# A change to a kernel

A Trainium2 kernel in Tile for eight cores. Each change is traced through the code before it is run; then its result is given, and at the end why.

## The kernel

This version passes the check below.

~~~python
import concourse.bass as bass
import concourse.tile as tile
from concourse import mybir
from concourse.libnrt import logical_to_physical_core_id, PhysicalAddress
from concourse.replica_groups import get_dma_mask_from_physical
N_CORES = 8
BF = mybir.dt.bfloat16
F32 = mybir.dt.float32
ACT = mybir.ActivationFunctionType
ALU = mybir.AluOpType
EPS = 1e-5
NG = 4
PADW = 272
TAPS = 17
W8 = ("core_a", "core_b", "hbm")
def input_shard_spec():
    return {"x": (W8, None, None), "adj": (W8, None, None)}
def kernel(tc, ins, outs):
    nc = tc.nc
    out = outs[0]
    x, adj = ins["x"], ins["adj"]
    def inp(name):
        return ins["L0_gnn_" + name]
    def col(ap, t=None):
        if t is None:
            return ap[:].rearrange("(p o) -> p o", o=1)
        return ap[:].rearrange("(t p) -> p t", p=128)
    with (
        tc.sbuf_pool(name="const", bufs=1) as const,
        tc.sbuf_pool(name="work", bufs=2) as work,
        tc.psum_pool(name="trp", bufs=3) as trp,
        tc.psum_pool(name="mmp", bufs=5) as mmp,
    ):
        ident = const.tile([128, 128], BF, name="ident")
        hident = const.tile([128, 128], BF, name="hident")
        ones = const.tile([1, 128], BF, name="ones")
        x_nat = const.tile([128, NG, 2, 128], BF, name="x_nat")
        adj_nat = const.tile([128, NG, 2, 256], BF, name="adj_nat")
        w2n = const.tile([128, 128, TAPS], BF, name="w2n")
        w2s = const.tile([128, 128, TAPS], BF, name="w2s")
        w2t = const.tile([128, TAPS, 128], BF, name="w2t")
        wsm = const.tile([128, 2, 128], BF, name="wsm")
        wse = const.tile([3, 128], BF, name="wse")
        wsmt = const.tile([128, 3, 128], BF, name="wsmt")
        wih = const.tile([128, 3, 256], BF, name="wih")
        whh = const.tile([128, 3, 128], BF, name="whh")
        wiht = const.tile([128, 6, 128], BF, name="wiht")
        whht = const.tile([128, 3, 128], BF, name="whht")
        bn = const.tile([128, 4, 2], BF, name="bn")
        bsd = const.tile([128, 2], F32, name="bsd")
        bsc = const.tile([128, 2], F32, name="bsc")
        bsh = const.tile([128, 2], F32, name="bsh")
        bih = const.tile([128, 3], BF, name="bih")
        bhh = const.tile([128, 3], BF, name="bhh")
        brz = const.tile([128, 2], F32, name="brz")
        bhn = const.tile([128, 1], F32, name="bhn")
        bnn = const.tile([128, 1], F32, name="bnn")
        bms = const.tile([1, 131], BF, name="bms")
        h0 = const.tile([128, NG, PADW], BF, name="h0")
        h1 = const.tile([128, NG, PADW], BF, name="h1")
        recv = const.tile([128, N_CORES, NG, 256], BF, name="recv")
        def xh(g0):
            return x[g0:g0 + 2].rearrange("g (p c) d -> p g c d", c=2)
        def ah(g0):
            return adj[g0:g0 + 2].rearrange("g (p c) m -> p g c m", c=2)
        nc.sync.dma_start(x_nat[:, 0:2], xh(0))
        nc.scalar.dma_start(w2n[:], inp("conv2_w")[:])
        nc.sync.dma_start(x_nat[:, 2:4], xh(2))
        nc.sync.dma_start(wsm[:, 0], inp("conv1_w")[:].rearrange("o i k -> o (i k)"))
        nc.sync.dma_start(wsm[:, 1], inp("w_msg")[:])
        nc.sync.dma_start(wse[:], inp("w_se")[:])
        nc.scalar.dma_start(adj_nat[:, 0:2], ah(0))
        nc.scalar.dma_start(adj_nat[:, 2:4], ah(2))
        nc.sync.dma_start(wih[:], inp("w_ih")[:].rearrange("(t p) i -> p t i", p=128))
        nc.sync.dma_start(whh[:], inp("w_hh")[:].rearrange("(t p) i -> p t i", p=128))
        nc.gpsimd.memset(ident[:], 1.0)
        nc.gpsimd.affine_select(
            out=ident[:], in_=ident[:], pattern=[[-1, 128]], compare_op=ALU.is_equal,
            fill=0.0, base=0, channel_multiplier=1,
        )
        for k, nm in enumerate(("v", "g", "m", "b")):
            for j in (1, 0):
                nc.gpsimd.dma_start(bn[:, k, j:j + 1], col(inp("bn%d_%s" % (j + 1, nm))))
        nc.gpsimd.dma_start(bms[:, 0:128], inp("b_msg")[:].rearrange("(o d) -> o d", o=1))
        nc.gpsimd.dma_start(bms[:, 128:131], inp("b_se")[:].rearrange("(o d) -> o d", o=1))
        nc.gpsimd.dma_start(bih[:], col(inp("b_ih"), 3))
        nc.gpsimd.dma_start(bhh[:], col(inp("b_hh"), 3))
        nc.vector.memset(ones[:], 1.0)
        for t in (h0, h1):
            nc.vector.memset(t[:, :, 0:8], 0.0)
            nc.vector.memset(t[:, :, 264:272], 0.0)
        nc.scalar.mul(hident[:], ident[:], 0.5)
        def layer_norm(g0):
            st = work.tile([128, 4, 6], F32, name="st")
            mv = work.tile([128, 4, 2], F32, name="mv")
            sd = work.tile([128, 4], F32, name="sd")
            rs = work.tile([128, 4], F32, name="rs")
            hn = work.tile([128, 4, 128], BF, name="hn")
            xs = x_nat[:, g0:g0 + 2].rearrange("p g c d -> p (g c) d")
            for k in range(4):
                nc.vector.bn_stats(st[:, k], xs[:, k])
            for k in range(4):
                nc.vector.bn_aggr(mv[:, k], st[:, k])
            nc.vector.tensor_scalar(sd[:], mv[:, :, 1], EPS, None, ALU.add)
            nc.scalar.activation(sd[:], sd[:], ACT.Sqrt)
            nc.vector.reciprocal(rs[:], sd[:])
            for k in range(4):
                nc.vector.tensor_scalar(
                    hn[:, k], xs[:, k], mv[:, k, 0:1], rs[:, k:k + 1], ALU.subtract, ALU.mult
                )
            ps = trp.tile([128, 8, 128], BF, name="tr")
            for k in range(4):
                nc.tensor.transpose(ps[:, k], hn[:, k], ident[:])
            nc.scalar.activation(
                h0[:, g0:g0 + 2, 8:264].rearrange("d g (p c) -> d g c p", c=2),
                ps[:, 0:4].rearrange("d (g c) p -> d g c p", c=2), ACT.Relu,
            )
        layer_norm(0)
        nc.vector.tensor_scalar(bsd[:], bn[:, 0], EPS, None, ALU.add)
        nc.scalar.activation(bsd[:], bsd[:], ACT.Sqrt)
        nc.vector.reciprocal(bsc[:], bsd[:])
        nc.vector.tensor_tensor(bsc[:], bsc[:], bn[:, 1], ALU.mult)
        nc.vector.tensor_tensor(bsh[:], bsc[:], bn[:, 2], ALU.mult)
        nc.vector.tensor_tensor(bsh[:], bn[:, 3], bsh[:], ALU.subtract)
        nc.vector.tensor_scalar(w2s[:], w2n[:], bsc[:, 1:2], None, ALU.mult)
        ps = trp.tile([128, 8, 128], BF, name="tr")
        nc.tensor.transpose(ps[:, 0], wsm[:, 0], ident[:])
        nc.tensor.transpose(ps[:, 1], wsm[:, 1], ident[:])
        nc.tensor.transpose(ps[:, 2, 0:4][:, 0:3], wse[:], ident[0:3, 0:3])
        nc.scalar.copy(wsmt[:, 0:2], ps[:, 0:2])
        nc.scalar.copy(wsmt[:, 2, 0:3], ps[:, 2, 0:3])
        layer_norm(2)
        for k0, k1 in ((0, 6), (6, 12), (12, 17)):
            ps = trp.tile([128, 8, 128], BF, name="tr")
            for k in range(k0, k1):
                nc.tensor.transpose(ps[:, k - k0], w2s[:, :, k], ident[:])
            nc.any.tensor_copy(w2t[:, k0:k1], ps[:, 0:k1 - k0])
        def conv1(g0):
            ps = mmp.tile([128, 2, 256], F32, name="mm")
            nc.tensor.matmul(ps[:], wsmt[:, 0], h0[:, g0:g0 + 2, 8:264], start=True, stop=True)
            nc.scalar.activation(
                h1[:, g0:g0 + 2, 8:264], ps[:], ACT.Relu, bias=bsh[:, 0:1], scale=bsc[:, 0:1]
            )
        def chunk(t, g, c, pad=8):
            return t[:, g, pad:pad + 256].rearrange("d (p c) -> d c p", c=2)[:, c]
        sAB = [None, None]
        msg = [None, None]
        xn = [None, None]
        xc = [None, None]
        def structure(hf):
            g0 = 2 * hf
            ps = mmp.tile([128, 512], F32, name="mm")
            sps = ps[:, 0:12].rearrange("p (c g r) -> p c g r", c=2, g=2)
            for c in range(2):
                for g in range(2):
                    nc.tensor.matmul(sps[:, c, g], chunk(h0, g0 + g, c), wsmt[:, 2, 0:3],
                                     start=True, stop=False)
                    nc.tensor.matmul(sps[:, c, g], ones[:], bms[:, 128:131],
                                     start=False, stop=True)
            s = work.tile([128, 2, 2, 3], F32, name="s")
            nc.scalar.copy(s[:], sps)
            A = work.tile([128, 2, 2, 32], BF, name="A")
            B = work.tile([128, 2, 2, 32], BF, name="B")
            p = work.tile([128, 2, 2, 3], F32, name="p")
            q = work.tile([128, 2, 2], F32, name="q")
            e = nc.gpsimd
            e.memset(A[:], 0.0)
            e.memset(B[:], 0.0)
            e.memset(A[:, :, :, 12:14], -1.0)
            e.memset(B[:, :, :, 14:16], 1.0)
            e.tensor_copy(B[:, :, :, 0:3], s[:])
            e.tensor_copy(B[:, :, :, 6:9], s[:])
            e.tensor_tensor(B[:, :, :, 3:6], s[:], B[:, :, :, 0:3], ALU.subtract)
            e.tensor_copy(B[:, :, :, 9:12], B[:, :, :, 3:6])
            e.tensor_scalar(A[:, :, :, 0:3], B[:, :, :, 0:3], 2.0, None, ALU.mult)
            e.tensor_scalar(A[:, :, :, 3:6], B[:, :, :, 0:3], 2.0, None, ALU.mult)
            e.tensor_scalar(A[:, :, :, 6:9], B[:, :, :, 3:6], 2.0, None, ALU.mult)
            e.tensor_scalar(A[:, :, :, 9:12], B[:, :, :, 3:6], 2.0, None, ALU.mult)
            e.tensor_tensor(p[:], s[:], s[:], ALU.mult)
            e.tensor_tensor(q[:], p[:, :, :, 0], p[:, :, :, 1], ALU.add)
            e.tensor_tensor(q[:], q[:], p[:, :, :, 2], ALU.add)
            e.tensor_copy(B[:, :, :, 12], q[:])
            e.tensor_tensor(B[:, :, :, 13], q[:], B[:, :, :, 12], ALU.subtract)
            e.tensor_scalar(A[:, :, :, 14:16], B[:, :, :, 12:14], -1.0, None, ALU.mult)
            pt = trp.tile([128, 8, 128], BF, name="tr")
            for c in range(2):
                nc.tensor.transpose(pt[0:64, c], A[:, c].rearrange("p g r -> p (g r)"), ident[:])
                nc.tensor.transpose(pt[0:64, 2 + c], B[:, c].rearrange("p g r -> p (g r)"), ident[:])
            ab = work.tile([64, 2, 256], BF, name="ab")
            nc.scalar.copy(ab[:].rearrange("k t n -> k (t n)"),
                           pt[0:64, 0:4].rearrange("k t n -> k (t n)"))
            sAB[hf] = ab
        def messages(hf):
            g0 = 2 * hf
            ps = mmp.tile([128, 2, 2, 128], F32, name="mm")
            m = work.tile([128, 2, 2, 128], BF, name="msg")
            for g in range(2):
                for c in range(2):
                    nc.tensor.matmul(ps[:, g, c], chunk(h0, g0 + g, c), wsmt[:, 1],
                                     start=True, stop=False)
                    nc.tensor.matmul(ps[:, g, c], ones[:], bms[:, 0:128], start=False, stop=True)
            nc.scalar.activation(m[:], ps[:], ACT.Relu)
            msg[hf] = m
        def attend(hf):
            g0 = 2 * hf
            mk = trp.tile([128, 2, 2, 2, 128], BF, name="tr")
            for g in range(2):
                a = adj_nat[:, g0 + g].rearrange("p c (q k) -> p c k q", k=2)
                for mc in range(2):
                    for c in range(2):
                        nc.tensor.transpose(mk[:, g, mc, c], a[:, c, mc], ident[:])
            ab = sAB[hf]
            am = work.tile([128, 2, 2, 256], BF, name="am")
            nps = mmp.tile([128, 2, 256], F32, name="mm")
            dps = [mmp.tile([128, 2, 256], F32, name="mm") for _ in range(2)]
            for mc in range(2):
                for g in range(2):
                    r = slice(32 * g, 32 * g + 32)
                    nc.tensor.matmul(dps[g][:, mc], ab[r, 0, mc * 128:mc * 128 + 128], ab[r, 1],
                                     start=True, stop=True)
            for g in range(2):
                ex = work.tile([128, 2, 256], BF, name="ex")
                nc.scalar.activation(ex[:], dps[g][:], ACT.Exp)
                nc.vector.tensor_tensor(
                    am[:, g], ex[:], mk[:, g].rearrange("m a c p -> m a (c p)"), ALU.mult)
            for g in range(2):
                for mc in range(2):
                    nc.tensor.matmul(nps[:, g], msg[hf][:, g, mc], am[:, g, mc],
                                     start=mc == 0, stop=mc == 1)
            xn[hf] = work.tile([128, 2, 256], BF, name="xn")
            nc.vector.tensor_copy(xn[hf][:].rearrange("d g (p c) -> d g c p", c=2),
                                  nps[:].rearrange("d g (c p) -> d g c p", c=2))
        def conv2(hf):
            g0 = 2 * hf
            ps = mmp.tile([128, 2, 256], F32, name="mm")
            nc.tensor.matmul(ps[:], ident[:], h0[:, g0:g0 + 2, 8:264], start=True, stop=False)
            for k in range(TAPS):
                nc.tensor.matmul(ps[:], w2t[:, k], h1[:, g0:g0 + 2, k:k + 256],
                                 start=False, stop=k == TAPS - 1)
            xc[hf] = work.tile([128, 2, 256], BF, name="xc")
            nc.scalar.activation(xc[hf][:], ps[:], ACT.Relu, bias=bsh[:, 1:2])
        ob = [const.tile([128, 2, 256], BF, name="ob%d" % i) for i in range(2)]
        def gru(hf):
            g0 = 2 * hf
            hh = h0[:, g0:g0 + 2, 8:264]
            def gate(t):
                ps = mmp.tile([128, 2, 256], F32, name="mm")
                nc.tensor.matmul(ps[:], whht[:, t], hh, start=True, stop=False)
                nc.tensor.matmul(ps[:], wiht[:, 2 * t + 1], xn[hf][:], start=False, stop=False)
                nc.tensor.matmul(ps[:], wiht[:, 2 * t], xc[hf][:], start=False, stop=t < 2)
                return ps
            p2 = mmp.tile([128, 2, 256], F32, name="mm")
            nc.tensor.matmul(p2[:], whht[:, 2], hh, start=True, stop=True)
            rp = gate(0)
            tr = work.tile([128, 2, 256], BF, name="tr_")
            nc.scalar.activation(tr[:], rp[:], ACT.Tanh, bias=brz[:, 0:1], scale=0.5)
            zp = gate(1)
            np_ = gate(2)
            q = work.tile([128, 2, 256], BF, name="q_")
            nc.vector.scalar_tensor_tensor(q[:], p2[:], bhn[:], tr[:], ALU.add, ALU.mult)
            nc.tensor.matmul(np_[:], ident[:], q[:], start=False, stop=True)
            tz = work.tile([128, 2, 256], BF, name="tz")
            nc.scalar.activation(tz[:], zp[:], ACT.Tanh, bias=brz[:, 1:2], scale=0.5)
            nn = work.tile([128, 2, 256], BF, name="nn")
            nc.scalar.activation(nn[:], np_[:], ACT.Tanh, bias=bnn[:])
            d = work.tile([128, 2, 256], BF, name="d_")
            nc.vector.tensor_tensor(d[:], hh, nn[:], ALU.subtract)
            e = work.tile([128, 2, 256], BF, name="e_")
            nc.vector.scalar_tensor_tensor(e[:], tz[:], 1.0, d[:], ALU.add, ALU.mult)
            po = mmp.tile([128, 2, 2, 128], F32, name="mm")
            for g in range(2):
                for c in range(2):
                    nc.tensor.matmul(po[:, g, c], chunk(nn, g, c, 0), ident[:], start=True, stop=False)
                    nc.tensor.matmul(po[:, g, c], chunk(e, g, c, 0), hident[:], start=False, stop=True)
            nc.vector.tensor_tensor(ob[hf][:].rearrange("p g (c d) -> p g c d", c=2), po[:],
                                    x_nat[:, g0:g0 + 2], ALU.add)
        conv1(0)
        structure(0)
        conv1(2)
        structure(1)
        messages(0)
        messages(1)
        nc.gpsimd.tensor_scalar(whh[:, 2], whh[:, 2], 0.5, None, ALU.mult)
        ps = trp.tile([128, 8, 128], BF, name="tr")
        for t in range(3):
            for b in range(2):
                nc.tensor.transpose(ps[:, 2 * t + b], wih[:, t, b * 128:b * 128 + 128], ident[:])
        nc.any.tensor_copy(wiht[:], ps[:, 0:6])
        ps = trp.tile([128, 8, 128], BF, name="tr")
        for t in range(3):
            nc.tensor.transpose(ps[:, t], whh[:, t], ident[:])
        nc.any.tensor_copy(whht[:], ps[:, 0:3])
        nc.gpsimd.tensor_tensor(brz[:], bih[:, 0:2], bhh[:, 0:2], ALU.add)
        nc.gpsimd.tensor_scalar(brz[:], brz[:], 0.5, None, ALU.mult)
        nc.gpsimd.tensor_scalar(bhn[:], bhh[:, 2:3], 0.5, None, ALU.mult)
        nc.gpsimd.tensor_tensor(bnn[:], bih[:, 2:3], bhn[:], ALU.add)
        with tc.collective(replica_groups=[list(range(N_CORES))], shared_outs=[recv[:]], sems=2) as cc:
            def exchange(hf):
                for arm in tc.SwitchCoreId([mybir.EngineType.Pool, mybir.EngineType.SP]):
                    rank = arm.logical % N_CORES
                    base = arm.logical - rank
                    def phys(r):
                        return logical_to_physical_core_id(base + r, arm.node_id_4)
                    def mask(r):
                        return get_dma_mask_from_physical(phys(r), phys(0))
                    gs = slice(2 * hf, 2 * hf + 2)
                    if rank:
                        to = PhysicalAddress.from_phys(phys(0), node_id=arm.node_id_4)
                        assert to.rid == arm.pa.rid
                        cc.remote_dma(
                            recv[:, rank, gs], ob[hf][:], remote_sem=cc.sems[hf],
                            pid=to.pnc, routing_id=to.rid, dma_engine_mask=mask(rank),
                        )
                    else:
                        total = sum(bin(mask(r)).count("1") for r in range(1, N_CORES))
                        o = out[:].rearrange("(r g) (p c) d -> g p r (c d)", g=NG, c=2)
                        for g in range(2):
                            nc.sync.dma_start(o[2 * hf + g][:, 0], ob[hf][:, g])
                        cc.wait_entry_barrier(synchronizes=[recv[:, :, gs]])
                        cc.wait_inc(cc.sems[hf], total, acquire=[recv[:, :, gs]])
                        for g in range(2):
                            nc.sync.dma_start(o[2 * hf + g][:, 1:], recv[:, 1:, 2 * hf + g])
            conv2(0)
            attend(0)
            conv2(1)
            gru(0)
            exchange(0)
            attend(1)
            gru(1)
            exchange(1)
~~~

## The check

Each version is built for the chip and then run in the instruction-level simulator with its race detector on. The run must end, and the outputs must be finite and agree with the reference within bounds. A version can fail by a data race, a semaphore race, a deadlock, NaN or inf, wrong values, a read of memory that it has not written, or a refusal by the build. The simulator fills memory that was never written with NaN and refuses most reads of bytes that still belong to an earlier tile. Tile gives a tile its slot at its first write; tiles of one tag take their slots in the order in which the code first writes them, while other ready work may be reordered; a deadlock over slots is found when the kernel is built. The race detector takes semaphore waits and drains, with what follows from them, as order. Queue order serves between TensorE's matmuls and transposes, except in the row-tile case below; on another engine it does not order a compute instruction's write after an earlier compute instruction's read, whatever the distance. It also counts as data races, when nothing orders them, two engines on one PSUM bank and 32-partition quadrant, reads included; two matmuls from different row tiles of one tiling mode into one bank and quadrant; and two Pool instructions in which different Q7 cores both read or both write the same 16 partitions, the cores being counted from each operand's start partition. A wait on an engine's compute instruction covers its earlier compute instructions. Most reads of SBUF or PSUM bytes last written under another tensor's name are refused, padding included.

## Change 1, to the kernel above

~~~diff
--- before.py
+++ after.py
@@ -1,5 +1,3 @@
-import concourse.bass as bass
-import concourse.tile as tile
 from concourse import mybir
 from concourse.libnrt import logical_to_physical_core_id, PhysicalAddress
 from concourse.replica_groups import get_dma_mask_from_physical
@@ -12,6 +10,7 @@
 NG = 4
 PADW = 272
 TAPS = 17
+ZW = 32
 W8 = ("core_a", "core_b", "hbm")
 def input_shard_spec():
     return {"x": (W8, None, None), "adj": (W8, None, None)}
@@ -19,6 +18,7 @@
     nc = tc.nc
     out = outs[0]
     x, adj = ins["x"], ins["adj"]
+    PE, A, V, G, S = nc.tensor, nc.scalar, nc.vector, nc.gpsimd, nc.sync
     def inp(name):
         return ins["L0_gnn_" + name]
     def col(ap, t=None):
@@ -27,275 +27,329 @@
         return ap[:].rearrange("(t p) -> p t", p=128)
     with (
         tc.sbuf_pool(name="const", bufs=1) as const,
-        tc.sbuf_pool(name="work", bufs=2) as work,
-        tc.psum_pool(name="trp", bufs=3) as trp,
-        tc.psum_pool(name="mmp", bufs=5) as mmp,
+        tc.psum_pool(name="psum", bufs=8) as psum,
+        tc.manual_schedule(),
     ):
-        ident = const.tile([128, 128], BF, name="ident")
-        hident = const.tile([128, 128], BF, name="hident")
-        ones = const.tile([1, 128], BF, name="ones")
-        x_nat = const.tile([128, NG, 2, 128], BF, name="x_nat")
-        adj_nat = const.tile([128, NG, 2, 256], BF, name="adj_nat")
-        w2n = const.tile([128, 128, TAPS], BF, name="w2n")
-        w2s = const.tile([128, 128, TAPS], BF, name="w2s")
-        w2t = const.tile([128, TAPS, 128], BF, name="w2t")
-        wsm = const.tile([128, 2, 128], BF, name="wsm")
-        wse = const.tile([3, 128], BF, name="wse")
-        wsmt = const.tile([128, 3, 128], BF, name="wsmt")
-        wih = const.tile([128, 3, 256], BF, name="wih")
-        whh = const.tile([128, 3, 128], BF, name="whh")
-        wiht = const.tile([128, 6, 128], BF, name="wiht")
-        whht = const.tile([128, 3, 128], BF, name="whht")
-        bn = const.tile([128, 4, 2], BF, name="bn")
-        bsd = const.tile([128, 2], F32, name="bsd")
-        bsc = const.tile([128, 2], F32, name="bsc")
-        bsh = const.tile([128, 2], F32, name="bsh")
-        bih = const.tile([128, 3], BF, name="bih")
-        bhh = const.tile([128, 3], BF, name="bhh")
-        brz = const.tile([128, 2], F32, name="brz")
-        bhn = const.tile([128, 1], F32, name="bhn")
-        bnn = const.tile([128, 1], F32, name="bnn")
-        bms = const.tile([1, 131], BF, name="bms")
-        h0 = const.tile([128, NG, PADW], BF, name="h0")
-        h1 = const.tile([128, NG, PADW], BF, name="h1")
-        recv = const.tile([128, N_CORES, NG, 256], BF, name="recv")
+        def sb(shape, name, dt=BF):
+            return const.tile(shape, dt, name=name)
+        def bank(shape, dt=F32):
+            return psum.tile(shape, dt, name="bank", tag="bank")
+        ident = sb([128, 128], "ident")
+        e0 = sb([128, 128], "e0")
+        warm = sb([128, 512], "warm")
+        x_nat = sb([128, NG, 2, 128], "x_nat")
+        adj_nat = sb([128, NG, 2, 256], "adj_nat")
+        w2n = sb([128, 128, TAPS], "w2n")
+        w2s = sb([128, 128, TAPS], "w2s")
+        w2t = sb([128, TAPS, 128], "w2t")
+        wc1 = sb([128, 128], "wc1")
+        wmg = sb([128, 128], "wmg")
+        wse = sb([3, 128], "wse")
+        wc1t = sb([128, 128], "wc1t")
+        wmgt = sb([128, 128], "wmgt")
+        wset = sb([128, 2, 3], "wset")
+        wih = sb([128, 3, 256], "wih")
+        whh = sb([128, 3, 128], "whh")
+        wiht = sb([128, 6, 128], "wiht")
+        whht = sb([128, 3, 128], "whht")
+        bn = [sb([128, 4], "bnp%d" % i) for i in range(2)]
+        rsd = [sb([128, 1], "rsd%d" % i, F32) for i in range(2)]
+        bsc = [sb([128, 1], "bsc%d" % i, F32) for i in range(2)]
+        bsh = [sb([128, 1], "bsh%d" % i, F32) for i in range(2)]
+        bih = sb([128, 3], "bih")
+        bhh = sb([128, 3], "bhh")
+        brz = sb([128, 2], "brz", F32)
+        bhn = sb([128, 1], "bhn", F32)
+        bnn = sb([128, 1], "bnn", F32)
+        bms = sb([128, 131], "bms")
+        junk = sb([1, 8], "junk", F32)
+        h0 = sb([128, NG, PADW], "h0")
+        h1 = sb([128, NG, PADW], "h1")
+        hn = sb([128, NG, 2, 128], "hn")
+        Z = sb([128, 2, (NG + 1) * ZW], "Z")
+        sp = sb([128, 2, NG, 3], "sp", F32)
+        sq = sb([128, 2, NG], "sq", F32)
+        ab = sb([128, 2, 256], "ab")
+        recv = sb([128, N_CORES, NG, 256], "recv")
+        ob = sb([128, NG, 2, 128], "ob")
         def xh(g0):
             return x[g0:g0 + 2].rearrange("g (p c) d -> p g c d", c=2)
         def ah(g0):
             return adj[g0:g0 + 2].rearrange("g (p c) m -> p g c m", c=2)
-        nc.sync.dma_start(x_nat[:, 0:2], xh(0))
-        nc.scalar.dma_start(w2n[:], inp("conv2_w")[:])
-        nc.sync.dma_start(x_nat[:, 2:4], xh(2))
-        nc.sync.dma_start(wsm[:, 0], inp("conv1_w")[:].rearrange("o i k -> o (i k)"))
-        nc.sync.dma_start(wsm[:, 1], inp("w_msg")[:])
-        nc.sync.dma_start(wse[:], inp("w_se")[:])
-        nc.scalar.dma_start(adj_nat[:, 0:2], ah(0))
-        nc.scalar.dma_start(adj_nat[:, 2:4], ah(2))
-        nc.sync.dma_start(wih[:], inp("w_ih")[:].rearrange("(t p) i -> p t i", p=128))
-        nc.sync.dma_start(whh[:], inp("w_hh")[:].rearrange("(t p) i -> p t i", p=128))
-        nc.gpsimd.memset(ident[:], 1.0)
-        nc.gpsimd.affine_select(
+        w2d = inp("conv2_w")
+        S.dma_start(x_nat[:, 0:2], xh(0))
+        A.dma_start(wc1[:], inp("conv1_w")[:].rearrange("o i k -> o (i k)"))
+        S.dma_start(w2n[:, 0:64], w2d[:, 0:64])
+        A.dma_start(bn[1][:, 0:1], col(inp("bn2_v")))
+        S.dma_start(bn[1][:, 1:2], col(inp("bn2_g")))
+        A.dma_start(w2n[:, 64:128], w2d[:, 64:128])
+        S.dma_start(x_nat[:, 2:4], xh(2))
+        S.dma_start(wmg[:], inp("w_msg")[:])
+        S.dma_start(wse[:], inp("w_se")[:])
+        S.dma_start(adj_nat[:, 0:2], ah(0))
+        S.dma_start(adj_nat[:, 2:4], ah(2))
+        S.dma_start(wih[:], inp("w_ih")[:].rearrange("(t p) i -> p t i", p=128))
+        S.dma_start(whh[:], inp("w_hh")[:].rearrange("(t p) i -> p t i", p=128))
+        V.memset(warm[:], 0.0)
+        V.memset(junk[:], 0.0)
+        V.memset(ident[:], 1.0)
+        V.memset(e0[:], 0.0)
+        V.memset(e0[0:1, :], 1.0)
+        V.memset(bms[:], 0.0)
+        for t in (h0, h1):
+            V.memset(t[:, :, 0:8], 0.0)
+            V.memset(t[:, :, 264:272], 0.0)
+        V.memset(Z[:], 0.0)
+        zv = Z[:].rearrange("p c (g k) -> p c g k", k=ZW)[:, :, 0:NG]
+        V.memset(zv[:, :, :, 18:20], -1.0)
+        A.activation(junk[:], junk[:], ACT.Tanh)
+        for k, nm in enumerate("vgmb"):
+            G.dma_start(bn[0][:, k:k + 1], col(inp("bn1_" + nm)))
+        G.affine_select(
             out=ident[:], in_=ident[:], pattern=[[-1, 128]], compare_op=ALU.is_equal,
             fill=0.0, base=0, channel_multiplier=1,
         )
-        for k, nm in enumerate(("v", "g", "m", "b")):
-            for j in (1, 0):
-                nc.gpsimd.dma_start(bn[:, k, j:j + 1], col(inp("bn%d_%s" % (j + 1, nm))))
-        nc.gpsimd.dma_start(bms[:, 0:128], inp("b_msg")[:].rearrange("(o d) -> o d", o=1))
-        nc.gpsimd.dma_start(bms[:, 128:131], inp("b_se")[:].rearrange("(o d) -> o d", o=1))
-        nc.gpsimd.dma_start(bih[:], col(inp("b_ih"), 3))
-        nc.gpsimd.dma_start(bhh[:], col(inp("b_hh"), 3))
-        nc.vector.memset(ones[:], 1.0)
-        for t in (h0, h1):
-            nc.vector.memset(t[:, :, 0:8], 0.0)
-            nc.vector.memset(t[:, :, 264:272], 0.0)
-        nc.scalar.mul(hident[:], ident[:], 0.5)
-        def layer_norm(g0):
-            st = work.tile([128, 4, 6], F32, name="st")
-            mv = work.tile([128, 4, 2], F32, name="mv")
-            sd = work.tile([128, 4], F32, name="sd")
-            rs = work.tile([128, 4], F32, name="rs")
-            hn = work.tile([128, 4, 128], BF, name="hn")
-            xs = x_nat[:, g0:g0 + 2].rearrange("p g c d -> p (g c) d")
+        wps = bank([128, 512])
+        for _ in range(15):
+            PE.matmul(wps[:], warm[:, 0:128], warm[:], start=True, stop=True)
+        def ln_stats(hf):
+            st = sb([128, 4, 6], "st%d" % hf, F32)
+            mv = sb([128, 4, 2], "mv%d" % hf, F32)
+            xs = x_nat[:, 2 * hf:2 * hf + 2].rearrange("p g c d -> p (g c) d")
             for k in range(4):
-                nc.vector.bn_stats(st[:, k], xs[:, k])
+                V.bn_stats(st[:, k], xs[:, k])
             for k in range(4):
-                nc.vector.bn_aggr(mv[:, k], st[:, k])
-            nc.vector.tensor_scalar(sd[:], mv[:, :, 1], EPS, None, ALU.add)
-            nc.scalar.activation(sd[:], sd[:], ACT.Sqrt)
-            nc.vector.reciprocal(rs[:], sd[:])
-            for k in range(4):
-                nc.vector.tensor_scalar(
-                    hn[:, k], xs[:, k], mv[:, k, 0:1], rs[:, k:k + 1], ALU.subtract, ALU.mult
-                )
-            ps = trp.tile([128, 8, 128], BF, name="tr")
-            for k in range(4):
-                nc.tensor.transpose(ps[:, k], hn[:, k], ident[:])
-            nc.scalar.activation(
-                h0[:, g0:g0 + 2, 8:264].rearrange("d g (p c) -> d g c p", c=2),
-                ps[:, 0:4].rearrange("d (g c) p -> d g c p", c=2), ACT.Relu,
-            )
-        layer_norm(0)
-        nc.vector.tensor_scalar(bsd[:], bn[:, 0], EPS, None, ALU.add)
-        nc.scalar.activation(bsd[:], bsd[:], ACT.Sqrt)
-        nc.vector.reciprocal(bsc[:], bsd[:])
-        nc.vector.tensor_tensor(bsc[:], bsc[:], bn[:, 1], ALU.mult)
-        nc.vector.tensor_tensor(bsh[:], bsc[:], bn[:, 2], ALU.mult)
-        nc.vector.tensor_tensor(bsh[:], bn[:, 3], bsh[:], ALU.subtract)
-        nc.vector.tensor_scalar(w2s[:], w2n[:], bsc[:, 1:2], None, ALU.mult)
-        ps = trp.tile([128, 8, 128], BF, name="tr")
-        nc.tensor.transpose(ps[:, 0], wsm[:, 0], ident[:])
-        nc.tensor.transpose(ps[:, 1], wsm[:, 1], ident[:])
-        nc.tensor.transpose(ps[:, 2, 0:4][:, 0:3], wse[:], ident[0:3, 0:3])
-        nc.scalar.copy(wsmt[:, 0:2], ps[:, 0:2])
-        nc.scalar.copy(wsmt[:, 2, 0:3], ps[:, 2, 0:3])
-        layer_norm(2)
-        for k0, k1 in ((0, 6), (6, 12), (12, 17)):
-            ps = trp.tile([128, 8, 128], BF, name="tr")
+                V.bn_aggr(mv[:, k], st[:, k])
+            return mv
+        def ln_rstd(hf, mv):
+            rs = sb([128, 4], "rs%d" % hf, F32)
+            G.tensor_scalar(rs[:], mv[:, :, 1], EPS, -0.5, ALU.add, ALU.pow)
+            return rs
+        def ln_norm(hf, mv, rs, k):
+            V.tensor_scalar(hn[:, 2 * hf + k // 2, k % 2], x_nat[:, 2 * hf + k // 2, k % 2],
+                            mv[:, k, 0:1], rs[:, k:k + 1], ALU.subtract, ALU.mult)
+        def bn_rstd(i):
+            G.tensor_scalar(rsd[i][:], bn[i][:, 0:1], EPS, -0.5, ALU.add, ALU.pow)
+        def bn_scale(i):
+            V.tensor_tensor(bsc[i][:], rsd[i][:], bn[i][:, 1:2], ALU.mult)
+        def bn_shift(i):
+            tmp = sb([128, 1], "bnt%d" % i, F32)
+            V.tensor_tensor(tmp[:], bsc[i][:], bn[i][:, 2:3], ALU.mult)
+            V.tensor_tensor(bsh[i][:], bn[i][:, 3:4], tmp[:], ALU.subtract)
+        def h_tr(ps, g):
+            for c in range(2):
+                PE.transpose(ps[:, g % 2, c], hn[:, g, c], ident[:])
+        def h_relu(ps, g):
+            A.activation(h0[:, g, 8:264].rearrange("d (p c) -> d c p", c=2), ps[:, g % 2], ACT.Relu)
+        mv0 = ln_stats(0)
+        bn_rstd(1)
+        rs0 = ln_rstd(0, mv0)
+        G.dma_start(bms[0:1, 128:131], inp("b_se")[:].rearrange("(o d) -> o d", o=1))
+        G.dma_start(bms[0:1, 0:128], inp("b_msg")[:].rearrange("(o d) -> o d", o=1))
+        bn_scale(1)
+        for k in range(4):
+            ln_norm(0, mv0, rs0, k)
+        V.tensor_scalar(w2s[:, 0:64], w2n[:, 0:64], bsc[1][:], None, ALU.mult)
+        V.tensor_scalar(w2s[:, 64:128], w2n[:, 64:128], bsc[1][:], None, ALU.mult)
+        wt = bank([128, 4, 128], BF)
+        PE.transpose(wt[:, 0], wc1[:], ident[:])
+        V.tensor_copy(wc1t[:], wt[:, 0])
+        hps = bank([128, 2, 2, 128], BF)
+        h_tr(hps, 0)
+        h_relu(hps, 0)
+        h_tr(hps, 1)
+        h_relu(hps, 1)
+        bn_rstd(0)
+        for k, nm in ((2, "m"), (3, "b")):
+            G.dma_start(bn[1][:, k:k + 1], col(inp("bn2_" + nm)))
+        bn_scale(0)
+        bn_shift(0)
+        def conv1(hf):
+            ps = bank([128, 2, 256])
+            PE.matmul(ps[:], wc1t[:], h0[:, 2 * hf:2 * hf + 2, 8:264], start=True, stop=True)
+            A.activation(h1[:, 2 * hf:2 * hf + 2, 8:264], ps[:], ACT.Relu, bias=bsh[0][:], scale=bsc[0][:])
+        def w2_tr(k0, k1):
+            ps = bank([128, 8, 128], BF)
             for k in range(k0, k1):
-                nc.tensor.transpose(ps[:, k - k0], w2s[:, :, k], ident[:])
-            nc.any.tensor_copy(w2t[:, k0:k1], ps[:, 0:k1 - k0])
-        def conv1(g0):
-            ps = mmp.tile([128, 2, 256], F32, name="mm")
-            nc.tensor.matmul(ps[:], wsmt[:, 0], h0[:, g0:g0 + 2, 8:264], start=True, stop=True)
-            nc.scalar.activation(
-                h1[:, g0:g0 + 2, 8:264], ps[:], ACT.Relu, bias=bsh[:, 0:1], scale=bsc[:, 0:1]
-            )
+                PE.transpose(ps[:, k - k0], w2s[:, :, k], ident[:])
+            return ps[:, 0:k1 - k0]
+        pa = w2_tr(0, 6)
+        V.tensor_copy(w2t[:, 0:6], pa)
+        conv1(0)
+        pb = w2_tr(6, 12)
+        V.tensor_copy(w2t[:, 6:12], pb)
+        pc = w2_tr(12, 17)
+        A.copy(w2t[:, 12:17], pc)
+        mv1 = ln_stats(1)
+        rs1 = ln_rstd(1, mv1)
+        G.dma_start(bih[:], col(inp("b_ih"), 3))
+        G.dma_start(bhh[:], col(inp("b_hh"), 3))
+        for k in range(4):
+            ln_norm(1, mv1, rs1, k)
+        PE.transpose(wt[:, 1], wmg[:], ident[:])
+        PE.transpose(wt[:, 2, 0:4][:, 0:3], wse[:], ident[0:3, 0:3])
+        A.copy(wmgt[:], wt[:, 1])
+        for j in range(2):
+            A.copy(wset[:, j], wt[:, 2, 0:3])
+        def mask_tr(hf):
+            mk = bank([128, 2, 2, 2, 128], BF)
+            for g in range(2):
+                a = adj_nat[:, 2 * hf + g].rearrange("p c (q k) -> p c k q", k=2)
+                for mc in range(2):
+                    for c in range(2):
+                        PE.transpose(mk[:, g, mc, c], a[:, c, mc], ident[:])
+            return mk
         def chunk(t, g, c, pad=8):
             return t[:, g, pad:pad + 256].rearrange("d (p c) -> d c p", c=2)[:, c]
-        sAB = [None, None]
-        msg = [None, None]
-        xn = [None, None]
-        xc = [None, None]
-        def structure(hf):
-            g0 = 2 * hf
-            ps = mmp.tile([128, 512], F32, name="mm")
-            sps = ps[:, 0:12].rearrange("p (c g r) -> p c g r", c=2, g=2)
-            for c in range(2):
-                for g in range(2):
-                    nc.tensor.matmul(sps[:, c, g], chunk(h0, g0 + g, c), wsmt[:, 2, 0:3],
-                                     start=True, stop=False)
-                    nc.tensor.matmul(sps[:, c, g], ones[:], bms[:, 128:131],
-                                     start=False, stop=True)
-            s = work.tile([128, 2, 2, 3], F32, name="s")
-            nc.scalar.copy(s[:], sps)
-            A = work.tile([128, 2, 2, 32], BF, name="A")
-            B = work.tile([128, 2, 2, 32], BF, name="B")
-            p = work.tile([128, 2, 2, 3], F32, name="p")
-            q = work.tile([128, 2, 2], F32, name="q")
-            e = nc.gpsimd
-            e.memset(A[:], 0.0)
-            e.memset(B[:], 0.0)
-            e.memset(A[:, :, :, 12:14], -1.0)
-            e.memset(B[:, :, :, 14:16], 1.0)
-            e.tensor_copy(B[:, :, :, 0:3], s[:])
-            e.tensor_copy(B[:, :, :, 6:9], s[:])
-            e.tensor_tensor(B[:, :, :, 3:6], s[:], B[:, :, :, 0:3], ALU.subtract)
-            e.tensor_copy(B[:, :, :, 9:12], B[:, :, :, 3:6])
-            e.tensor_scalar(A[:, :, :, 0:3], B[:, :, :, 0:3], 2.0, None, ALU.mult)
-            e.tensor_scalar(A[:, :, :, 3:6], B[:, :, :, 0:3], 2.0, None, ALU.mult)
-            e.tensor_scalar(A[:, :, :, 6:9], B[:, :, :, 3:6], 2.0, None, ALU.mult)
-            e.tensor_scalar(A[:, :, :, 9:12], B[:, :, :, 3:6], 2.0, None, ALU.mult)
-            e.tensor_tensor(p[:], s[:], s[:], ALU.mult)
-            e.tensor_tensor(q[:], p[:, :, :, 0], p[:, :, :, 1], ALU.add)
-            e.tensor_tensor(q[:], q[:], p[:, :, :, 2], ALU.add)
-            e.tensor_copy(B[:, :, :, 12], q[:])
-            e.tensor_tensor(B[:, :, :, 13], q[:], B[:, :, :, 12], ALU.subtract)
-            e.tensor_scalar(A[:, :, :, 14:16], B[:, :, :, 12:14], -1.0, None, ALU.mult)
-            pt = trp.tile([128, 8, 128], BF, name="tr")
-            for c in range(2):
-                nc.tensor.transpose(pt[0:64, c], A[:, c].rearrange("p g r -> p (g r)"), ident[:])
-                nc.tensor.transpose(pt[0:64, 2 + c], B[:, c].rearrange("p g r -> p (g r)"), ident[:])
-            ab = work.tile([64, 2, 256], BF, name="ab")
-            nc.scalar.copy(ab[:].rearrange("k t n -> k (t n)"),
-                           pt[0:64, 0:4].rearrange("k t n -> k (t n)"))
-            sAB[hf] = ab
-        def messages(hf):
-            g0 = 2 * hf
-            ps = mmp.tile([128, 2, 2, 128], F32, name="mm")
-            m = work.tile([128, 2, 2, 128], BF, name="msg")
+        def conv2_mm(ps, gs, taps):
+            for k in taps:
+                if k < 0:
+                    PE.matmul(ps, ident[:], h0[:, gs, 8:264], start=True, stop=False)
+                else:
+                    PE.matmul(ps, w2t[:, k], h1[:, gs, k:k + 256], start=False, stop=k == TAPS - 1)
+        mk = [None, None]
+        msg = [sb([128, 2, 2, 128], "msg%d" % i) for i in range(2)]
+        def msg_mm(hf):
+            ps = bank([128, 2, 2, 128])
             for g in range(2):
                 for c in range(2):
-                    nc.tensor.matmul(ps[:, g, c], chunk(h0, g0 + g, c), wsmt[:, 1],
-                                     start=True, stop=False)
-                    nc.tensor.matmul(ps[:, g, c], ones[:], bms[:, 0:128], start=False, stop=True)
-            nc.scalar.activation(m[:], ps[:], ACT.Relu)
-            msg[hf] = m
-        def attend(hf):
-            g0 = 2 * hf
-            mk = trp.tile([128, 2, 2, 2, 128], BF, name="tr")
-            for g in range(2):
-                a = adj_nat[:, g0 + g].rearrange("p c (q k) -> p c k q", k=2)
-                for mc in range(2):
-                    for c in range(2):
-                        nc.tensor.transpose(mk[:, g, mc, c], a[:, c, mc], ident[:])
-            ab = sAB[hf]
-            am = work.tile([128, 2, 2, 256], BF, name="am")
-            nps = mmp.tile([128, 2, 256], F32, name="mm")
-            dps = [mmp.tile([128, 2, 256], F32, name="mm") for _ in range(2)]
+                    PE.matmul(ps[:, g, c], chunk(h0, 2 * hf + g, c), wmgt[:], start=True, stop=False)
+            PE.matmul(ps[:].rearrange("p g c d -> p (g c) d"), e0[:],
+                      bms[:, 0:128].unsqueeze(1).to_broadcast([128, 4, 128]), start=False, stop=True)
+            A.activation(msg[hf][:], ps[:], ACT.Relu)
+        c2a = bank([128, 2, 256])
+        conv2_mm(c2a[:], slice(0, 2), range(-1, 7))
+        mk[0] = mask_tr(0)
+        hps = bank([128, 2, 2, 128], BF)
+        h_tr(hps, 2)
+        h_relu(hps, 2)
+        h_tr(hps, 3)
+        h_relu(hps, 3)
+        conv2_mm(c2a[:], slice(0, 2), range(7, 14))
+        conv1(1)
+        sps = bank([128, 2, NG, 2, 3])
+        for c in range(2):
+            for g in range(NG):
+                PE.matmul(sps[:, c, g], chunk(h0, g, c), wset[:], start=True, stop=False)
+        PE.matmul(sps[:].rearrange("p c g s r -> p (c g s) r"), e0[:],
+                  bms[:, 128:131].unsqueeze(1).to_broadcast([128, 16, 3]), start=False, stop=True)
+        conv2_mm(c2a[:], slice(0, 2), range(14, 17))
+        s6 = sps[:].rearrange("p c g s r -> p c g (s r)")
+        V.tensor_copy(zv[:, :, :, 3:9], s6)
+        A.activation(sp[:], s6[:, :, :, 0:3], ACT.Square, scale=0.5 ** 0.5)
+        V.tensor_tensor(zv[:, :, :, 0:3], s6[:, :, :, 0:3], zv[:, :, :, 3:6], ALU.subtract)
+        V.tensor_reduce(sq[:], sp[:], mybir.AxisListType.X, ALU.add)
+        V.tensor_tensor(zv[:, :, :, 9:12], s6[:, :, :, 0:3], zv[:, :, :, 3:6], ALU.subtract)
+        V.tensor_copy(zv[:, :, :, 15], sq[:])
+        V.tensor_copy(zv[:, :, :, 21], sq[:])
+        V.tensor_tensor(zv[:, :, :, 16], sq[:], zv[:, :, :, 15], ALU.subtract)
+        V.tensor_tensor(zv[:, :, :, 22], sq[:], zv[:, :, :, 15], ALU.subtract)
+        bn_shift(1)
+        xc = sb([128, NG, 256], "xc")
+        A.activation(xc[:, 0:2], c2a[:], ACT.Relu, bias=bsh[1][:])
+        msg_mm(0)
+        mk[1] = mask_tr(1)
+        zp = bank([128, 2, 2, 128], BF)
+        for w in range(2):
+            for c in range(2):
+                PE.transpose(zp[:, w, c], Z[:, c, 3 * w:3 * w + 128], ident[:])
+        V.tensor_copy(ab[:], zp[:].rearrange("k w c p -> k w (c p)"))
+        msg_mm(1)
+        G.tensor_scalar(whh[:, 2], whh[:, 2], 0.5, None, ALU.mult)
+        G.tensor_tensor(brz[:], bih[:, 0:2], bhh[:, 0:2], ALU.add)
+        G.tensor_scalar(brz[:], brz[:], 0.5, None, ALU.mult)
+        G.tensor_scalar(bhn[:], bhh[:, 2:3], 0.5, None, ALU.mult)
+        G.tensor_tensor(bnn[:], bih[:, 2:3], bhn[:], ALU.add)
+        ps = bank([128, 8, 128], BF)
+        for t in range(3):
+            for b in range(2):
+                PE.transpose(ps[:, 2 * t + b], wih[:, t, b * 128:b * 128 + 128], ident[:])
+        V.tensor_copy(wiht[:], ps[:, 0:6])
+        ps = bank([128, 8, 128], BF)
+        for t in range(3):
+            PE.transpose(ps[:, t], whh[:, t], ident[:])
+        V.tensor_copy(whht[:], ps[:, 0:3])
+        ex = sb([128, NG, 2, 256], "ex")
+        am = sb([128, NG, 2, 256], "am")
+        xn = sb([128, NG, 256], "xn")
+        def dist(g):
+            ps = bank([128, 2, 256])
+            r = slice(32 * g, 32 * g + 32)
             for mc in range(2):
-                for g in range(2):
-                    r = slice(32 * g, 32 * g + 32)
-                    nc.tensor.matmul(dps[g][:, mc], ab[r, 0, mc * 128:mc * 128 + 128], ab[r, 1],
-                                     start=True, stop=True)
-            for g in range(2):
-                ex = work.tile([128, 2, 256], BF, name="ex")
-                nc.scalar.activation(ex[:], dps[g][:], ACT.Exp)
-                nc.vector.tensor_tensor(
-                    am[:, g], ex[:], mk[:, g].rearrange("m a c p -> m a (c p)"), ALU.mult)
+                PE.matmul(ps[:, mc], ab[r, 0, mc * 128:mc * 128 + 128], ab[r, 1],
+                          start=True, stop=True)
+            A.activation(ex[:, g], ps[:], ACT.Exp, scale=2.0)
+            V.tensor_tensor(am[:, g], ex[:, g], mk[g // 2][:, g % 2].rearrange("m a c p -> m a (c p)"), ALU.mult)
+        def nmp(hf):
+            ps = bank([128, 2, 256])
             for g in range(2):
                 for mc in range(2):
-                    nc.tensor.matmul(nps[:, g], msg[hf][:, g, mc], am[:, g, mc],
-                                     start=mc == 0, stop=mc == 1)
-            xn[hf] = work.tile([128, 2, 256], BF, name="xn")
-            nc.vector.tensor_copy(xn[hf][:].rearrange("d g (p c) -> d g c p", c=2),
-                                  nps[:].rearrange("d g (c p) -> d g c p", c=2))
-        def conv2(hf):
-            g0 = 2 * hf
-            ps = mmp.tile([128, 2, 256], F32, name="mm")
-            nc.tensor.matmul(ps[:], ident[:], h0[:, g0:g0 + 2, 8:264], start=True, stop=False)
-            for k in range(TAPS):
-                nc.tensor.matmul(ps[:], w2t[:, k], h1[:, g0:g0 + 2, k:k + 256],
-                                 start=False, stop=k == TAPS - 1)
-            xc[hf] = work.tile([128, 2, 256], BF, name="xc")
-            nc.scalar.activation(xc[hf][:], ps[:], ACT.Relu, bias=bsh[:, 1:2])
-        ob = [const.tile([128, 2, 256], BF, name="ob%d" % i) for i in range(2)]
-        def gru(hf):
-            g0 = 2 * hf
-            hh = h0[:, g0:g0 + 2, 8:264]
-            def gate(t):
-                ps = mmp.tile([128, 2, 256], F32, name="mm")
-                nc.tensor.matmul(ps[:], whht[:, t], hh, start=True, stop=False)
-                nc.tensor.matmul(ps[:], wiht[:, 2 * t + 1], xn[hf][:], start=False, stop=False)
-                nc.tensor.matmul(ps[:], wiht[:, 2 * t], xc[hf][:], start=False, stop=t < 2)
-                return ps
-            p2 = mmp.tile([128, 2, 256], F32, name="mm")
-            nc.tensor.matmul(p2[:], whht[:, 2], hh, start=True, stop=True)
-            rp = gate(0)
-            tr = work.tile([128, 2, 256], BF, name="tr_")
-            nc.scalar.activation(tr[:], rp[:], ACT.Tanh, bias=brz[:, 0:1], scale=0.5)
-            zp = gate(1)
-            np_ = gate(2)
-            q = work.tile([128, 2, 256], BF, name="q_")
-            nc.vector.scalar_tensor_tensor(q[:], p2[:], bhn[:], tr[:], ALU.add, ALU.mult)
-            nc.tensor.matmul(np_[:], ident[:], q[:], start=False, stop=True)
-            tz = work.tile([128, 2, 256], BF, name="tz")
-            nc.scalar.activation(tz[:], zp[:], ACT.Tanh, bias=brz[:, 1:2], scale=0.5)
-            nn = work.tile([128, 2, 256], BF, name="nn")
-            nc.scalar.activation(nn[:], np_[:], ACT.Tanh, bias=bnn[:])
-            d = work.tile([128, 2, 256], BF, name="d_")
-            nc.vector.tensor_tensor(d[:], hh, nn[:], ALU.subtract)
-            e = work.tile([128, 2, 256], BF, name="e_")
-            nc.vector.scalar_tensor_tensor(e[:], tz[:], 1.0, d[:], ALU.add, ALU.mult)
-            po = mmp.tile([128, 2, 2, 128], F32, name="mm")
-            for g in range(2):
+                    PE.matmul(ps[:, g], msg[hf][:, g, mc], am[:, 2 * hf + g, mc],
+                              start=mc == 0, stop=mc == 1)
+            V.tensor_copy(xn[:, 2 * hf:2 * hf + 2].rearrange("d g (p c) -> d g c p", c=2),
+                          ps[:].rearrange("d g (c p) -> d g c p", c=2))
+        def gru_pre(gs):
+            n = gs.stop - gs.start
+            hh = h0[:, gs, 8:264]
+            p = [bank([128, n, 256]) for _ in range(4)]
+            PE.matmul(p[3][:], whht[:, 2], hh, start=True, stop=True)
+            for t in range(2):
+                PE.matmul(p[t][:], whht[:, t], hh, start=True, stop=False)
+                PE.matmul(p[t][:], wiht[:, 2 * t + 1], xn[:, gs], start=False, stop=False)
+            PE.matmul(p[2][:], wiht[:, 5], xn[:, gs], start=True, stop=False)
+            return p
+        def gru_main(gs, p, nm):
+            n = gs.stop - gs.start
+            hh = h0[:, gs, 8:264]
+            rp, zp, np_, p2 = p
+            def t_(name):
+                return sb([128, n, 256], name + nm)
+            PE.matmul(rp[:], wiht[:, 0], xc[:, gs], start=False, stop=True)
+            tr = t_("tr")
+            A.activation(tr[:], rp[:], ACT.Tanh, bias=brz[:, 0:1], scale=0.5)
+            PE.matmul(np_[:], wiht[:, 4], xc[:, gs], start=False, stop=False)
+            PE.matmul(zp[:], wiht[:, 2], xc[:, gs], start=False, stop=True)
+            q = t_("q")
+            V.scalar_tensor_tensor(q[:], p2[:], bhn[:], tr[:], ALU.add, ALU.mult)
+            tz = t_("tz")
+            A.activation(tz[:], zp[:], ACT.Tanh, bias=brz[:, 1:2], scale=0.5)
+            return rp, tz, np_, q
+        def gru_mid(gs, np_, q, nm):
+            n = gs.stop - gs.start
+            PE.matmul(np_[:], ident[:], q[:], start=False, stop=True)
+            nn = sb([128, n, 256], "nn" + nm)
+            A.activation(nn[:], np_[:], ACT.Tanh, bias=bnn[:])
+            return nn
+        def gru_post(gs, tz, nn, nm):
+            n = gs.stop - gs.start
+            hh = h0[:, gs, 8:264]
+            zc = sb([128, n, 256], "zc" + nm)
+            V.tensor_scalar(zc[:], tz[:], 0.5, 0.5, ALU.mult, ALU.add)
+            d = sb([128, n, 256], "d" + nm)
+            V.tensor_tensor(d[:], hh, nn[:], ALU.subtract)
+            e = sb([128, n, 256], "e" + nm)
+            V.tensor_tensor(e[:], zc[:], d[:], ALU.mult)
+            f = sb([128, n, 256], "f" + nm)
+            V.tensor_tensor(f[:], nn[:], e[:], ALU.add)
+            return f
+        def gru_out(gs, f):
+            n = gs.stop - gs.start
+            po = bank([128, n, 2, 128], BF)
+            for g in range(n):
                 for c in range(2):
-                    nc.tensor.matmul(po[:, g, c], chunk(nn, g, c, 0), ident[:], start=True, stop=False)
-                    nc.tensor.matmul(po[:, g, c], chunk(e, g, c, 0), hident[:], start=False, stop=True)
-            nc.vector.tensor_tensor(ob[hf][:].rearrange("p g (c d) -> p g c d", c=2), po[:],
-                                    x_nat[:, g0:g0 + 2], ALU.add)
-        conv1(0)
-        structure(0)
-        conv1(2)
-        structure(1)
-        messages(0)
-        messages(1)
-        nc.gpsimd.tensor_scalar(whh[:, 2], whh[:, 2], 0.5, None, ALU.mult)
-        ps = trp.tile([128, 8, 128], BF, name="tr")
-        for t in range(3):
-            for b in range(2):
-                nc.tensor.transpose(ps[:, 2 * t + b], wih[:, t, b * 128:b * 128 + 128], ident[:])
-        nc.any.tensor_copy(wiht[:], ps[:, 0:6])
-        ps = trp.tile([128, 8, 128], BF, name="tr")
-        for t in range(3):
-            nc.tensor.transpose(ps[:, t], whh[:, t], ident[:])
-        nc.any.tensor_copy(whht[:], ps[:, 0:3])
-        nc.gpsimd.tensor_tensor(brz[:], bih[:, 0:2], bhh[:, 0:2], ALU.add)
-        nc.gpsimd.tensor_scalar(brz[:], brz[:], 0.5, None, ALU.mult)
-        nc.gpsimd.tensor_scalar(bhn[:], bhh[:, 2:3], 0.5, None, ALU.mult)
-        nc.gpsimd.tensor_tensor(bnn[:], bih[:, 2:3], bhn[:], ALU.add)
-        with tc.collective(replica_groups=[list(range(N_CORES))], shared_outs=[recv[:]], sems=2) as cc:
-            def exchange(hf):
+                    PE.transpose(po[:, g, c], chunk(f, g, c, 0), ident[:])
+            V.tensor_tensor(ob[:, gs], po[:], x_nat[:, gs], ALU.add)
+        P0, P2, P3 = slice(0, 2), slice(2, 3), slice(3, 4)
+        for g in range(2):
+            dist(g)
+        c2b = bank([128, 1, 256])
+        conv2_mm(c2b[:], P2, range(-1, 9))
+        nmp(0)
+        conv2_mm(c2b[:], P2, range(9, 17))
+        A.activation(xc[:, P2], c2b[:], ACT.Relu, bias=bsh[1][:])
+        with tc.collective(replica_groups=[list(range(N_CORES))], shared_outs=[recv[:]], sems=3) as cc:
+            def exchange(i, gs):
+                n = gs.stop - gs.start
                 for arm in tc.SwitchCoreId([mybir.EngineType.Pool, mybir.EngineType.SP]):
                     rank = arm.logical % N_CORES
                     base = arm.logical - rank
@@ -303,28 +357,47 @@
                         return logical_to_physical_core_id(base + r, arm.node_id_4)
                     def mask(r):
                         return get_dma_mask_from_physical(phys(r), phys(0))
-                    gs = slice(2 * hf, 2 * hf + 2)
+                    rv = recv[:].rearrange("p r g k -> p g r k")
                     if rank:
                         to = PhysicalAddress.from_phys(phys(0), node_id=arm.node_id_4)
                         assert to.rid == arm.pa.rid
                         cc.remote_dma(
-                            recv[:, rank, gs], ob[hf][:], remote_sem=cc.sems[hf],
+                            recv[:, rank, gs], ob[:, gs].rearrange("p g c d -> p g (c d)"),
+                            remote_sem=cc.sems[i],
                             pid=to.pnc, routing_id=to.rid, dma_engine_mask=mask(rank),
                         )
                     else:
                         total = sum(bin(mask(r)).count("1") for r in range(1, N_CORES))
                         o = out[:].rearrange("(r g) (p c) d -> g p r (c d)", g=NG, c=2)
-                        for g in range(2):
-                            nc.sync.dma_start(o[2 * hf + g][:, 0], ob[hf][:, g])
+                        for g in range(gs.start, gs.stop):
+                            nc.sync.dma_start(o[g][:, 0], ob[:, g].rearrange("p c d -> p (c d)"))
                         cc.wait_entry_barrier(synchronizes=[recv[:, :, gs]])
-                        cc.wait_inc(cc.sems[hf], total, acquire=[recv[:, :, gs]])
-                        for g in range(2):
-                            nc.sync.dma_start(o[2 * hf + g][:, 1:], recv[:, 1:, 2 * hf + g])
-            conv2(0)
-            attend(0)
-            conv2(1)
-            gru(0)
-            exchange(0)
-            attend(1)
-            gru(1)
-            exchange(1)
+                        cc.wait_inc(cc.sems[i], total, acquire=[recv[:, :, gs]])
+                        for g in range(gs.start, gs.stop):
+                            nc.sync.dma_start(o[g][:, 1:], recv[:, 1:, g])
+            p = gru_pre(P0)
+            _, tz, np_, q = gru_main(P0, p, "a")
+            for g in range(2, 4):
+                dist(g)
+            nn = gru_mid(P0, np_, q, "a")
+            f = gru_post(P0, tz, nn, "a")
+            c2c = bank([128, 1, 256])
+            conv2_mm(c2c[:], P3, range(-1, 8))
+            gru_out(P0, f)
+            nmp(1)
+            exchange(0, P0)
+            p = gru_pre(P2)
+            _, tz, np_, q = gru_main(P2, p, "b")
+            conv2_mm(c2c[:], P3, range(8, 14))
+            nn = gru_mid(P2, np_, q, "b")
+            f = gru_post(P2, tz, nn, "b")
+            conv2_mm(c2c[:], P3, range(14, 17))
+            A.activation(xc[:, P3], c2c[:], ACT.Relu, bias=bsh[1][:])
+            gru_out(P2, f)
+            exchange(1, P2)
+            p = gru_pre(P3)
+            _, tz, np_, q = gru_main(P3, p, "c")
+            nn = gru_mid(P3, np_, q, "c")
+            f = gru_post(P3, tz, nn, "c")
+            gru_out(P3, f)
+            exchange(2, P3)
~~~

### Trace

1. The diff in order.
 - Pools and handles: `work`, `trp` and `mmp` go. One `psum` pool remains with `bufs=8`, tag `bank`, under `tc.manual_schedule()`. Engine aliases are added.
 - Tiles: new are, among others, `e0`, `warm`, `Z`, `sp`, `sq`, `wset`, split `bn`/`bsc`/`bsh`, and one `ob`. `bms` grows to 128 partitions.
 - Loads are reordered, memsets move to V, and 15 warm-up matmuls go into `wps`.
 - Layer norm and BN use `ALU.pow` on G instead of Sqrt.
 - `conv1`, `w2_tr` and `conv2_mm` are split and interleaved.
 - `msg_mm` and `sps`: the bias matmul moves out of the loops and becomes one matmul over the whole output.
 - `Z` replaces A and B in the distance. `dist`, `nmp` and the five GRU functions follow, with three exchanges (`sems=3`).

2. Bank slots. The first writes run `wps`, `wt`, `hps`, `pa`, conv1, `pb`, `pc`, `c2a`, `mk[0]`, second `hps`, conv1, `sps`, msg 0, `mk[1]`, `zp`, msg 1, wiht, whht, dist 0, dist 1, and so on. Does a ninth tile wait for something later than itself? At `mk[0]`, `wps` has no reader left. `wt` ends at the `wset` copies, before `c2a`. During the second `hps`, `c2a` and `mk[0]` are held, and short-lived tiles take the rest. At `gru_pre(P0)`, `mk[1]` plus four gate tiles make 5; dist 2 and dist 3 make 7. Slots come from the free pool, so at most eight are needed.

3. Unwritten bytes. `bms` is memset over 128 partitions, then row 0 is filled by two DMAs. `e0` is zero except row 0, which is 1.0, so `e0.T @ bms` gives row 0 of `bms` on every output partition. `Z` is zeroed in full, [128, 2, 160]. The window `3 * w:3 * w + 128` ends at 131, within 160. All of these have writers ahead of their readers.

4. Distance algebra. Per group of 32, columns 0–2 hold low parts, 3–8 the high parts twice, 9–11 low, 15/16 half the squared norm, 18/19 are -1, and 21/22 half the norm again. Window 0 times window 1 pairs k with k+3: low·high, high·high, high·low, 15·18, 16·19, 18·21 and 19·22. Columns 29–31 meet the next group's 0–2, but they are zero themselves. With `scale=2.0` this is minus the squared distance. The algebra holds if `sps` holds the right projections.

5. `sps` matmuls. The loop issues, for c in 0..1 and g in 0..3:
`PE.matmul(sps[:, c, g], chunk(h0, g, c), wset[:], start=True, stop=False)`
and after all eight, one `e0` matmul over all 48 columns with `start=False`. Do the projections of the first seven survive to be added to? Each writes 6 fp32 columns of one bank on 128 partitions. The Trainium skill's PSUM page states that a matmul with the first flag clears the written bits over the whole 2 KiB bank on the quadrants it writes, not only its own columns. By hand:
 - (0,0): bits cleared bank-wide, columns 0–5 written and set.
 - (0,1): bits cleared bank-wide, columns 0–5 included; data stays; 6–11 set.
 - Middle, (1,0): only columns 24–29 set.
 - Last, (1,3): only columns 42–47 set.
The bias matmul then meets clear bits on columns 0–41 and overwrites them with `b_se`. Only columns 42–47 become projection plus bias.

6. Is this a mere change of order from the earlier code? There, each region's start matmul was followed at once by its own accumulating `ones` matmul, before the next start. A later clear could not hurt a finished sum, since only bits are cleared. Here seven groups are still open when the next start arrives. The page lists exactly that: a second first-flagged matmul in one bank and quadrant makes the first group's next matmul overwrite, with no error raised.

7. `msg_mm` matmuls. Four start matmuls of 128 columns each, then
`PE.matmul(ps[:].rearrange("p g c d -> p (g c) d"), e0[:], ... start=False, stop=True)`.
After (1,1), only columns 384–511 have bits set. Columns 0–383 get `b_msg` alone. After the Relu, three of four chunks of `msg[hf]` hold `relu(b_msg)`, the same for every node, in both halves. `nmp` then contracts these with `am`. The numbers stay finite: all but one chunk has s equal to the bias, and Exp sees values near or below zero.

8. Do these reach the output? `xn` feeds `wiht[:, 1]`, `wiht[:, 3]` and `wiht[:, 5]` in all gates, so most of the neighbour message for every graph is lost. The residual `x_nat` does not hide an altered gate input.

9. The other accumulation groups. `c2a`, `c2b` and `c2c` each own a bank with one start. `nmp` finishes g=0 before g=1 starts. Gate tiles have one start each, with `np_` opened by `wiht[:, 5]` and closed by `q`. `dist` regions are complete single matmuls. Sound.

10. Row tiles. `dist(g)` runs K=32 at row `32 * g`, both `mc` writes from the same row tile into their own bank, and an ACT read precedes reuse. No row-tile pair conflicts there.

11. V and ACT both read `sps`, and PE writes `hps` and `wt` between reads. Tile serialises two engines on one bank of a tensor, so those accesses are ordered.

12. Pool operands all start at partition 0, so cores keep to their own partitions. G touches no PSUM. The transposes write bf16 to bf16 banks with unit steps and even counts, apart from the 3-wide `wse` one, whose padding half-word is unused. Whether G takes `ALU.pow` the Trainium skill does not say, and no verdict rests on it.

13. Exchange: three semaphores, one per part; each waits for `total` from that part's senders before `recv[:, 1:, g]` is stored. Part 1 is graph 2 and part 2 is graph 3; disjoint bytes.

14. Weighing. By the PSUM page's rule the overwrite in `sps` and `msg_mm` follows on every schedule, because TensorE writes land in issue order and the flags are fixed. It raises no race and leaves no NaN. The forecast is an ended run with finite outputs that disagree with the reference. The remaining doubt is a build check elsewhere, or whether the loss falls inside the bounds.

Verdict before the run: it gives wrong values (chance of passing: 8 in 100).

### Result

The version was refused by the build.

~~~text
AssertionError: tensor_scalar on nc.gpsimd: op0=add and op1=pow must each be one of bypass, add, subtract, mult, max, min, is_equal, is_gt, is_ge, is_le, is_lt, the Pool engine's TENSOR_SCALAR op set (neuron-cc: NCC_IXCG966 "Instruction engine check failed (Pool)"; a bit-vector op pair is a Vector-engine-only form there, NCC_IBIR766). not_equal and the bit-vector ops run on nc.vector.tensor_scalar; divide, pow, mod and abs_max on neither engine's tensor_scalar
~~~

## Trying a fix

The message refuses a `tensor_scalar` on `nc.gpsimd` with `op0=add` and `op1=pow`; `pow` is outside Pool's set and on neither engine's `tensor_scalar`. Change 1 wrote that pair in `ln_rstd` and `bn_rstd`, each called twice. The repair must supply (variance + EPS) to the power -0.5 otherwise: the add stays on G, A takes Sqrt, V takes the reciprocal. Moving the line to V would not do. The build stopped before any values, so by the PSUM page's rule the overwrites of trace steps 5 and 7 still stand: 7 of 8 start matmuls in `sps` and 3 of 4 in `msg_mm` lose their projections. Only the first matmul of each bank should clear the bits; the others then overwrite on clear bits, and the single `e0` matmul adds everywhere.

~~~diff
--- before.py
+++ after.py
@@ -124,5 +124,8 @@
         def ln_rstd(hf, mv):
             rs = sb([128, 4], "rs%d" % hf, F32)
-            G.tensor_scalar(rs[:], mv[:, :, 1], EPS, -0.5, ALU.add, ALU.pow)
+            sd = sb([128, 4], "sd%d" % hf, F32)
+            G.tensor_scalar(sd[:], mv[:, :, 1], EPS, None, ALU.add)
+            A.activation(sd[:], sd[:], ACT.Sqrt)
+            V.reciprocal(rs[:], sd[:])
             return rs
         def ln_norm(hf, mv, rs, k):
@@ -130,5 +133,8 @@
                             mv[:, k, 0:1], rs[:, k:k + 1], ALU.subtract, ALU.mult)
         def bn_rstd(i):
-            G.tensor_scalar(rsd[i][:], bn[i][:, 0:1], EPS, -0.5, ALU.add, ALU.pow)
+            bsd = sb([128, 1], "bsd%d" % i, F32)
+            G.tensor_scalar(bsd[:], bn[i][:, 0:1], EPS, None, ALU.add)
+            A.activation(bsd[:], bsd[:], ACT.Sqrt)
+            V.reciprocal(rsd[i][:], bsd[:])
         def bn_scale(i):
             V.tensor_tensor(bsc[i][:], rsd[i][:], bn[i][:, 1:2], ALU.mult)
@@ -214,5 +220,6 @@
             for g in range(2):
                 for c in range(2):
-                    PE.matmul(ps[:, g, c], chunk(h0, 2 * hf + g, c), wmgt[:], start=True, stop=False)
+                    PE.matmul(ps[:, g, c], chunk(h0, 2 * hf + g, c), wmgt[:],
+                              start=g == 0 and c == 0, stop=False)
             PE.matmul(ps[:].rearrange("p g c d -> p (g c) d"), e0[:],
                       bms[:, 0:128].unsqueeze(1).to_broadcast([128, 4, 128]), start=False, stop=True)
@@ -231,5 +238,6 @@
         for c in range(2):
             for g in range(NG):
-                PE.matmul(sps[:, c, g], chunk(h0, g, c), wset[:], start=True, stop=False)
+                PE.matmul(sps[:, c, g], chunk(h0, g, c), wset[:],
+                          start=c == 0 and g == 0, stop=False)
         PE.matmul(sps[:].rearrange("p c g s r -> p (c g s) r"), e0[:],
                   bms[:, 128:131].unsqueeze(1).to_broadcast([128, 16, 3]), start=False, stop=True)
~~~

No `pow` is left, and the three steps are ones the first kernel used. One clear per bank lets all 48 columns of `sps` and all 512 of `msg_mm` keep their projections under the bias. Four small fp32 tiles are added and no bank. The remaining risk is another build refusal or a race further on, since nothing past `ln_rstd` or `bn_rstd` has been built; `tensor_reduce` and the three-part exchange are untried. Chance of passing: 72 in 100.

The patched version gave wrong values.

~~~text
AssertionError: relative error 5.141998e-02 > 2e-2
assert 0.051419977307792554 < 0.02
~~~

### A second try, on top of the first

The first fault is gone: the build passed and the run ended with finite values. A second fault, which the refusal hid, now shows as relative error 5.141998e-02 against 2e-2. With `tr` = tanh(r/2), the reset gate is 0.5 + 0.5·`tr`. `whh[:, 2]` and `bhn` already carry 0.5, so the candidate needs P + P·`tr`, where P is `p2` plus `bhn`. The first kernel put the plain `p2` part into `np_` through `gate(2)`, which opens with `whht[:, 2]`. Change 1's `gru_pre` opens `p[2]` with `wiht[:, 5]`; then come only `wiht[:, 4]` and `q`, which is P·`tr`, while `bnn` returns just the bias. The recurrent half is missing for all 4 graphs. The repair restores that matmul as the opener in `gru_pre`, where `whht` and `hh` are ready, leaving `q` and `bnn` correct.

~~~diff
--- before.py
+++ after.py
@@ -305,5 +305,6 @@
                 PE.matmul(p[t][:], whht[:, t], hh, start=True, stop=False)
                 PE.matmul(p[t][:], wiht[:, 2 * t + 1], xn[:, gs], start=False, stop=False)
-            PE.matmul(p[2][:], wiht[:, 5], xn[:, gs], start=True, stop=False)
+            PE.matmul(p[2][:], whht[:, 2], hh, start=True, stop=False)
+            PE.matmul(p[2][:], wiht[:, 5], xn[:, gs], start=False, stop=False)
             return p
         def gru_main(gs, p, nm):
~~~

`np_` then sums `whht[:, 2]`, `wiht[:, 5]`, `wiht[:, 4]` and `q`, the same four terms as in the first kernel, in one bank with one clear. The patch adds one matmul per part, three in all, and no tile, bank or engine pair, so races and slots stay as they passed up to the comparison. The distance columns, masks, taps and output blend recount as equal to the first kernel's. What remains is bf16 rounding or a term overlooked. Chance of passing: 90 in 100.

The patched version passed the check.

The run confirms the last patch: its one hunk separates relative error 5.141998e-02 from a pass, so the missing matmul was a real fault, and restoring it cures it. The pow and first-flag hunks passed only together; no run isolates the flags. Nothing ran on a chip. The forecast's "The distance columns [...] recount as equal to the first kernel's" is false: change 1 drops that kernel's low·low products. The patch gives up the one-instruction `ALU.pow` form.

## Why change 1 failed

Two faults are borne out by the runs, and they need different rules.

The first is the Pool engine's closed op set for `tensor_scalar`, which the build's message prints. Before the change, the add ran on V, `ACT.Sqrt` on A and `reciprocal` on V, so no pow was asked of any engine.

The second is a term lost from the gate sum. A PSUM group holds only what its matmuls add, and no build check or race check compares that with the formula. Before the change, `gate(t)` treated t = 2 like the other gates except for its `stop` flag: it issued the `whht`, `xn` and `xc` matmuls for every t, and `whht[:, 2]` times `hh` came with them. `gru_pre` split off the candidate by hand and left it out.

The lost projections of steps 5 and 7 rest on the written-bits rule of the Trainium skill's PSUM page. No run shows them alone.

On a chip. The build refuses this version, so no program exists and nothing reaches a chip.

The trace in hindsight. Step 12 went wrong. It raised whether G takes `ALU.pow`, wrote that "no verdict rests on it", and dropped the question. Everything rested on it: the refusal comes before any value exists. The change had put in an op that the passing kernel uses nowhere, and step 1 named that replacement. Step 14's forecast of an ended run with finite outputs fell with it.

Steps 5 to 7 found a further fault that the bits rule supports. The failing version never reached a run, and the first try mended it together with pow, so its effect was not measured. Step 8 overstates it in "for every graph": the surviving chunk is (1,1) of each half, so graphs 0 and 2 lose both message chunks, while graphs 1 and 3 lose one of two.

Step 9 is false in calling the gate groups "Sound". It counted starts and stops and did not compare the terms with those of `gate(2)`. The first try carried the same oversight and gave wrong values; the patched version, with the matmul restored, passed.

To carry over. When a change puts a new ALU op into a `tensor_scalar` or moves one to another engine, check both ops against the set which that engine accepts before tracing values; `pow` is in neither Pool's nor Vector's. When it rewrites accumulation groups, list each old group's matmuls and first flags against the new ones.
